# A change to a kernel

A Trainium2 kernel in Tile for eight cores. Each change is traced through the code before it is run; then its result is given, and at the end why.

## The inputs

From the reference program:

~~~python
kernel_name = 'mk_recurrent_d2_jaxref_r8_aeaab0'
~~~

The reference program's inputs, by name, type and shape, before any split over the cores:

~~~text
L0_attn_hidden_states: bfloat16 [2, 512, 256]
L0_attn_Wq: bfloat16 [256, 256]
L0_attn_Wk: bfloat16 [256, 64]
L0_attn_Wv: bfloat16 [256, 64]
L0_attn_Wo: bfloat16 [256, 256]
L0_ffn_w_gate_up: bfloat16 [2048, 256]
L0_ffn_w_down: bfloat16 [256, 1024]
L1_attn_W_in: bfloat16 [768, 256]
L1_attn_b_in: bfloat16 [768]
L1_attn_W_out: bfloat16 [256, 256]
L1_attn_b_out: bfloat16 [256]
L1_ffn_router_w: bfloat16 [256, 8]
L1_ffn_gate_w: bfloat16 [8, 256, 512]
L1_ffn_up_w: bfloat16 [8, 256, 512]
L1_ffn_down_w: bfloat16 [8, 512, 256]
~~~

## The kernel

This version passes the check below.

~~~python
import numpy as np
import ml_dtypes
from concourse import mybir
import concourse.bass as bass
BF = mybir.dt.bfloat16
F32 = mybir.dt.float32
F16 = mybir.dt.float16
U32 = mybir.dt.uint32
ALU = mybir.AluOpType
AX = mybir.AxisListType
ACTF = mybir.ActivationFunctionType
ENG = mybir.EngineType
THETA = 10000.0
def input_shard_spec():
    return {"L0_attn_hidden_states": ("core_a", None, None)}
def _tables():
    f0 = 1.0 / THETA ** (np.arange(0, 8, 2, dtype=np.float32) / 8.0)
    pos = np.arange(512, dtype=np.float32)
    ang = pos[:, None] * np.repeat(f0, 2)[None, :]
    sg8 = np.where(np.arange(8) % 2 == 0, -1.0, 1.0)[None, :]
    cs0 = np.concatenate([np.cos(ang), np.ones((512, 8)), np.sin(ang) * sg8], axis=1).astype(np.float32)
    f1 = 1.0 / THETA ** (np.arange(0, 128, 2, dtype=np.float32) / 128.0)
    a1 = pos[:, None] * np.repeat(f1, 2)[None, :]
    c1, s1 = np.cos(a1), np.sin(a1) * np.where(np.arange(128) % 2 == 0, -1.0, 1.0)[None, :]
    own = np.zeros((8, 128, 4 * 128 + 8), np.float32)
    for r in range(8):
        t = slice((r % 4) * 128, (r % 4) * 128 + 128)
        own[r, :, 0:128] = c1[t].T
        own[r, :, 128:256] = s1[t].T
        own[r, :, 256:384] = c1[t]
        own[r, :, 384:512] = s1[t]
        own[r, :, 512 + (r // 4) * 4: 516 + (r // 4) * 4] = 1.0
    cst = np.zeros((128, 128 + 8), np.float32)
    cst[:, 0:128] = np.eye(128)
    cst[:, 128:136] = np.arange(8)[None, :]
    bf = ml_dtypes.bfloat16
    return cs0, own.reshape(8 * 128, 520).astype(bf), cst.astype(bf)
def kernel(tc, ins, outs):
    nc = tc.nc
    V, A, G, T, S = nc.vector, nc.scalar, nc.gpsimd, nc.tensor, nc.sync
    cs0_np, own_np, cst_np = _tables()
    cs0_d = nc.inline_tensor(cs0_np, name="cs0_tab")
    own_d = nc.inline_tensor(own_np, name="own_tab")
    cst_d = nc.inline_tensor(cst_np, name="cst_tab")
    x = ins["L0_attn_hidden_states"][:, :, :].rearrange("b s d -> (b s) d")
    out = outs[0]
    with tc.sbuf_pool(name="c", bufs=1) as cp, tc.sbuf_pool(name="w", bufs=2) as wp, \
            tc.psum_pool(name="ps", bufs=1) as pp, \
            tc.manual_schedule(engines={ENG.PE, ENG.Activation, ENG.DVE, ENG.Pool, ENG.SP}):
        bank = {"S": 3, "T": 2, "mp": 1, "gu": 1, "ops": 1}
        def ps(tag, shape, dt=F32):
            return pp.tile(shape, dt, name=tag, tag=tag, bufs=bank[tag])
        xb = cp.tile([128, 4, 256], BF, name="xb")
        A.dma_start(out=xb[:], in_=x.rearrange("(a p) d -> p a d", p=128))
        xT = cp.tile([128, 2, 512], BF, name="xT")
        S.dma_start_transpose(out=xT[:], in_=x)
        wx = cp.tile([128, 2, 544], BF, name="wx")
        A.dma_start(out=wx[:, :, 0:64], in_=ins["L0_attn_Wk"].rearrange("(k p) c -> p k c", p=128))
        A.dma_start(out=wx[:, :, 64:128], in_=ins["L0_attn_Wv"].rearrange("(k p) c -> p k c", p=128))
        A.dma_start(out=wx[:, :, 160:416], in_=ins["L0_attn_Wq"].rearrange("(k p) c -> p k c", p=128))
        cst = cp.tile([128, 136], BF, name="cst")
        S.dma_start(out=cst[:], in_=cst_d[:, :])
        rpk = cp.tile([128, 4, 24], F32, name="rpk")
        S.dma_start(out=rpk[:], in_=cs0_d[:, :].rearrange("(a p) c -> p a c", p=128))
        wguT = cp.tile([128, 2, 2048], BF, name="wguT")
        wgu = ins["L0_ffn_w_gate_up"]
        for c in range(2):
            for g in (0, 1024):
                S.dma_start_transpose(out=wguT[:, :, g + c * 512:g + c * 512 + 512], in_=wgu[g + c * 512:g + c * 512 + 512, :])
        wdT = cp.tile([128, 8, 256], BF, name="wdT")
        S.dma_start_transpose(out=wdT[:], in_=ins["L0_ffn_w_down"][:, :])
        winT = cp.tile([128, 2, 768], BF, name="winT")
        S.dma_start_transpose(out=winT[:], in_=ins["L1_attn_W_in"][:, :])
        woT = cp.tile([128, 2, 256], BF, name="woT")
        S.dma_start_transpose(out=woT[:], in_=ins["L1_attn_W_out"][:, :])
        wo = cp.tile([128, 2, 256], BF, name="wo")
        S.dma_start(out=wo[:], in_=ins["L0_attn_Wo"].rearrange("(k p) c -> p k c", p=128))
        bpad = cp.tile([1, 1024 + 128], BF, name="bpad")
        S.dma_start(out=bpad[0:1, 0:768], in_=ins["L1_attn_b_in"].rearrange("(o n) -> o n", o=1))
        S.dma_start(out=bpad[0:1, 768:1024], in_=ins["L1_attn_b_out"].rearrange("(o n) -> o n", o=1))
        rw = cp.tile([128, 2, 8], BF, name="rw")
        S.dma_start(out=rw[:], in_=ins["L1_ffn_router_w"].rearrange("(k p) e -> p k e", p=128))
        pids = S.partition_id()
        own = cp.tile([128, 520], BF, name="own")
        S.dma_start(out=own[:], in_=own_d[bass.ds(pids * 128, 128), :])
        gw = [cp.tile([128, 2, 512], BF, name=f"gw{e}") for e in range(8)]
        uw = [cp.tile([128, 2, 512], BF, name=f"uw{e}") for e in range(8)]
        dw = [cp.tile([128, 4, 256], BF, name=f"dw{e}") for e in range(8)]
        for e in range(8):
            S.dma_start(out=gw[e][:], in_=ins["L1_ffn_gate_w"][e].rearrange("(k p) i -> p k i", p=128))
            S.dma_start(out=uw[e][:], in_=ins["L1_ffn_up_w"][e].rearrange("(k p) i -> p k i", p=128))
            S.dma_start(out=dw[e][:], in_=ins["L1_ffn_down_w"][e].rearrange("(k p) i -> p k i", p=128))
        pidp = T.partition_id()
        pidv = V.partition_id()
        idb = cst[:, 0:128]
        meanw = cp.tile([128, 128], BF, name="meanw")
        V.memset(meanw[:], 1.0 / 256)
        onesb = cp.tile([1, 128], BF, name="onesb")
        V.memset(onesb[:], 1.0)
        mhalf = cp.tile([128, 4], F32, name="mhalf")
        V.memset(mhalf[:], -0.5)
        kx = cp.tile([128, 16, 64], BF, name="kx")
        V.memset(kx[:], 0.0)
        V.memset(kx[:, :, 48:49], 1.0)
        qx = cp.tile([128, 2, 4, 2, 64], BF, name="qx")
        V.memset(qx[:], 0.0)
        negm = cp.tile([128, 8, 128], BF, name="negm")
        V.memset(negm[:], 0.0)
        ve = cp.tile([128, 4, 4, 33], BF, name="ve")
        V.memset(ve[:], 1.0)
        dum = cp.tile([128, 8], F32, name="dum")
        V.memset(dum[:], 0.0)
        A.activation(dum[:, 0:4], dum[:, 4:8], ACTF.Exp)
        for lo, n, b in ((128, 4, 0), (416, 16, 160)):
            src = wx[:, :, b:b + n * 16].rearrange("p k (h d) -> p k h d", d=16)
            dst = wx[:, :, lo:lo + n * 8].rearrange("p k (h d) -> p k h d", d=8)
            for o in range(2):
                for k in range(2):
                    G.tensor_copy(dst[:, k, :, o:8:2], src[:, k, :, 1 - o:8:2])
        ssq = cp.tile([128, 4], F32, name="ssq")
        for i in range(4):
            sqd = wp.tile([128, 256], BF, name="sqd")
            A.activation(sqd[:], xb[:, i, :], ACTF.Square, scale=1.0 / 16, accum_out=ssq[:, i:i + 1])
        mps = ps("gu", [128, 4])
        for i in range(4):
            for k in range(2):
                T.matmul(mps[:, i:i + 1], lhsT=xT[:, k, i * 128:(i + 1) * 128], rhs=meanw[:, 0:1], start=k == 0, stop=k == 1)
        csk = ps("S", [128, 160])
        csq = ps("S", [128, 384])
        for k in range(2):
            T.matmul(csk[:], lhsT=meanw[:], rhs=wx[:, k, 0:160], start=k == 0, stop=k == 1)
        kvp = [ps("T", [128, 2, 160]) for _ in range(2)]
        for i in range(4):
            for k in range(2):
                T.matmul(kvp[i // 2][:, i % 2, :], lhsT=xT[:, k, i * 128:(i + 1) * 128], rhs=wx[:, k, 0:160], start=k == 0, stop=k == 1)
        for k in range(2):
            T.matmul(csq[:], lhsT=meanw[:], rhs=wx[:, k, 160:544], start=k == 0, stop=k == 1)
        qps = ps("S", [128, 384])
        for k in range(2):
            T.matmul(qps[:], lhsT=xT[:, k, bass.ds((pidp % 4) * 128, 128)], rhs=wx[:, k, 160:544], start=k == 0, stop=k == 1)
        cs = cp.tile([128, 544], F32, name="cs")
        A.activation(cs[:, 0:160], csk[:], ACTF.Copy, scale=256.0)
        A.activation(cs[:, 160:544], csq[:], ACTF.Copy, scale=256.0)
        sc = cp.tile([128, 4, 2], F32, name="sc")
        V.tensor_scalar(out=sc[:, :, 1], in0=mps[:], scalar1=-1.0, scalar2=None, op0=ALU.mult)
        m2 = cp.tile([128, 4], F32, name="m2")
        V.scalar_tensor_tensor(out=m2[:], in0=sc[:, :, 1], scalar=-1.0, in1=sc[:, :, 1], op0=ALU.mult, op1=ALU.mult)
        var = cp.tile([128, 4], F32, name="var")
        V.scalar_tensor_tensor(out=var[:], in0=ssq[:], scalar=1e-5, in1=m2[:], op0=ALU.add, op1=ALU.add)
        G.tensor_tensor(out=sc[:, :, 0], in0=var[:], in1=mhalf[:], op=ALU.pow)
        kvu = cp.tile([128, 4, 160], F32, name="kvu")
        for i in range(4):
            V.scalar_tensor_tensor(out=kvu[:, i, :], in0=cs[:, 0:160], scalar=sc[:, i, 1:2], in1=kvp[i // 2][:, i % 2, :], op0=ALU.mult, op1=ALU.add)
        so = cp.tile([128, 2], F32, name="so")
        own_v = pidv % 4
        V.tensor_copy(so[:].unsqueeze(1), sc[:, bass.ds(own_v, 1), :])
        qu = cp.tile([128, 384], F32, name="qu")
        V.scalar_tensor_tensor(out=qu[:], in0=cs[:, 160:544], scalar=so[:, 1:2], in1=qps[:], op0=ALU.mult, op1=ALU.add)
        rk = cp.tile([128, 4, 24], F32, name="rk")
        V.tensor_tensor(out=rk[:], in0=rpk[:], in1=sc[:, :, 0:1].broadcast_to([128, 4, 24]), op=ALU.mult)
        rq = cp.tile([128, 24], F32, name="rq")
        V.tensor_scalar(out=rq[:].unsqueeze(1), in0=rk[:, bass.ds(own_v, 1), :], scalar1=0.25, scalar2=None, op0=ALU.mult)
        kn = cp.tile([128, 4, 4, 16], F32, name="kn")
        ks = cp.tile([128, 4, 4, 8], F32, name="ks")
        V.tensor_tensor(out=kn[:], in0=kvu[:, :, 0:64].rearrange("p t (v d) -> p t v d", d=16), in1=rk[:, :, 0:16].unsqueeze(2).broadcast_to([128, 4, 4, 16]), op=ALU.mult)
        V.tensor_tensor(out=ks[:], in0=kvu[:, :, 128:160].rearrange("p t (v d) -> p t v d", d=8), in1=rk[:, :, 16:24].unsqueeze(2).broadcast_to([128, 4, 4, 8]), op=ALU.mult)
        V.tensor_tensor(out=kn[:, :, :, 0:8], in0=kn[:, :, :, 0:8], in1=ks[:], op=ALU.add)
        knf = kn[:].rearrange("p t v d -> p (t v) d")
        A.copy(kx[:, :, 0:32].rearrange("p a (r d) -> p a r d", r=2), knf.unsqueeze(2).broadcast_to([128, 16, 2, 16]))
        qn = cp.tile([128, 16, 16], F32, name="qn")
        qs = cp.tile([128, 16, 8], F32, name="qs")
        V.tensor_tensor(out=qn[:], in0=qu[:, 0:256].rearrange("p (h d) -> p h d", d=16), in1=rq[:, 0:16].unsqueeze(1).broadcast_to([128, 16, 16]), op=ALU.mult)
        V.tensor_tensor(out=qs[:], in0=qu[:, 256:384].rearrange("p (h d) -> p h d", d=8), in1=rq[:, 16:24].unsqueeze(1).broadcast_to([128, 16, 8]), op=ALU.mult)
        V.tensor_tensor(out=qn[:, :, 0:8], in0=qn[:, :, 0:8], in1=qs[:], op=ALU.add)
        qxf = qx[:].rearrange("p a j u c -> p (a j) (u c)")
        qv = [qn[:, vp * 8:vp * 8 + 8, :].rearrange("p (u j) d -> p j u d", u=2) for vp in range(2)]
        for vp in range(2):
            A.copy(qx[:, vp, :, :, 0:16], qv[vp])
            A.copy(qx[:, vp, :, :, 32:48], qv[vp])
        V.tensor_tensor(out=kx[:, :, 32:48], in0=knf, in1=kx[:, :, 0:16], op=ALU.subtract)
        for vp in range(2):
            V.tensor_tensor(out=qx[:, vp, :, :, 16:32], in0=qv[vp], in1=qx[:, vp, :, :, 0:16], op=ALU.subtract)
        xo = cp.tile([128, 256], BF, name="xo")
        V.tensor_copy(xo[:].unsqueeze(1), xb[:, bass.ds(own_v, 1), :])
        xn = cp.tile([128, 256], F32, name="xn")
        xh = cp.tile([128, 2, 256], BF, name="xh")
        V.tensor_scalar(out=xn[:], in0=xo[:], scalar1=so[:, 1:2], scalar2=so[:, 0:1], op0=ALU.add, op1=ALU.mult)
        G.tensor_copy(xh[:, 0, :], xn[:])
        G.tensor_tensor(out=xh[:, 1, :], in0=xn[:], in1=xh[:, 0, :], op=ALU.subtract)
        vn = cp.tile([128, 4, 64], F32, name="vn")
        G.tensor_tensor(out=vn[:], in0=kvu[:, :, 64:128], in1=sc[:, :, 0:1].broadcast_to([128, 4, 64]), op=ALU.mult)
        vv = vn[:].rearrange("p t (v d) -> p t v d", v=4)
        G.tensor_copy(ve[:, :, :, 0:16], vv)
        G.tensor_tensor(out=ve[:, :, :, 16:32], in0=vv, in1=ve[:, :, :, 0:16], op=ALU.subtract)
        kT = cp.tile([128, 2, 512], BF, name="kT")
        kxf = kx[:].rearrange("p (t v) c -> p t (v c)", v=4)
        qT = cp.tile([128, 8, 128], BF, name="qT")
        for vp in range(2):
            ktp = ps("T", [128, 512], BF)
            for t in range(4):
                T.transpose(ktp[:, t * 128:(t + 1) * 128], kxf[:, t, vp * 128:(vp + 1) * 128], idb)
            A.copy(kT[:, vp, :], ktp[:])
            qtp = ps("mp" if vp else "gu", [128, 4, 128], BF)
            for j in range(4):
                T.transpose(qtp[:, j, :], qxf[:, vp * 4 + j, :], idb)
            (V.tensor_copy if vp == 0 else A.copy)(qT[:, vp * 4:vp * 4 + 4, :], qtp[:])
        xhp = ps("ops", [128, 4, 128], BF)
        for u in range(2):
            for k in range(2):
                T.transpose(xhp[:, u * 2 + k, :], xh[:, u, k * 128:(k + 1) * 128], idb)
        xhT = cp.tile([128, 4, 128], BF, name="xhT")
        A.copy(xhT[:], xhp[:])
        q2 = cp.tile([128, 8, 128], BF, name="q2")
        atT = cp.tile([128, 2, 2, 128], BF, name="atT")
        rc = cp.tile([128, 16], F32, name="rc")
        af = cp.tile([128, 16, 16], F32, name="af")
        ah = cp.tile([128, 2, 2, 128], BF, name="ah")
        h0 = cp.tile([128, 2, 8, 128], BF, name="h0")
        sS, opsT, pT = {}, {}, {}
        def strip(u):
            return slice(64 * u, 64 * u + 64)
        def Smm(w, u):
            if w > 7:
                return
            sS[w, u] = ps("S", [128, 512])
            T.matmul(sS[w, u][:], lhsT=qT[strip(u), w, :], rhs=kT[strip(u), w // 4, :], start=True, stop=True, tile_position=(64 * u, 0))
        def mx(w, u):
            if w > 7:
                return
            V.tensor_reduce(out=negm[:, w, 64 * u + 48:64 * u + 49], in_=sS[w, u][:], axis=AX.X, op=ALU.max, negate=True)
        def aug(w):
            if w > 7:
                return
            mp = ps("mp", [128, 128])
            T.matmul(mp[:], lhsT=idb, rhs=qT[:, w, :], start=True, stop=False)
            T.matmul(mp[:], lhsT=negm[:, w, :], rhs=idb, start=False, stop=True)
            A.copy(q2[:, w, :], mp[:])
        def st(w, u):
            sp = ps("T", [128, 4, 128])
            for t in range(4):
                T.matmul(sp[:, t, :], lhsT=kT[strip(u), w // 4, t * 128:(t + 1) * 128], rhs=q2[strip(u), w, :], start=True, stop=True, tile_position=(64 * u, 0))
            pT[w, u] = wp.tile([128, 4, 128], F16, name="pT", tag="pT", bufs=5)
            A.activation(pT[w, u][:], sp[:], ACTF.Exp)
        def pv(w, u):
            if w < 0:
                return
            vp, j = w // 4, w % 4
            if j == 0 and u == 0:
                opsT[vp] = ps("ops", [128, 8, 33])
            for t in range(4):
                T.matmul(opsT[vp][:, u * 4 + j, :], lhsT=pT[w, u][:, t, :], rhs=ve[:, t, vp * 2 + u, :], start=t == 0, stop=t == 3)
        def norm(vp):
            o = opsT[vp]
            hs = slice(vp * 8, vp * 8 + 8)
            V.reciprocal(rc[:, hs], o[:, :, 32])
            V.tensor_reduce(out=af[:, hs, :], in_=o[:, :, 0:32].rearrange("p h (s d) -> p h d s", s=2), axis=AX.X, op=ALU.add)
            V.tensor_tensor(out=af[:, hs, :], in0=af[:, hs, :], in1=rc[:, hs].unsqueeze(2).broadcast_to([128, 8, 16]), op=ALU.mult)
            avf = af[:, hs, :].rearrange("p h d -> p (h d)")
            E = V if vp else G
            E.tensor_copy(ah[:, vp, 0, :], avf)
            E.tensor_tensor(out=ah[:, vp, 1, :], in0=avf, in1=ah[:, vp, 0, :], op=ALU.subtract)
        def normT(vp):
            tp = ps("mp", [128, 2, 128], BF)
            for u in range(2):
                T.transpose(tp[:, u, :], ah[:, vp, u, :], idb)
            (V.tensor_copy if vp else A.copy)(atT[:, vp], tp[:])
        gu = {}
        def ffn_mm(n):
            c, m = divmod(n, 16)
            if m == 0:
                gu[c] = ps("gu", [128, 4, 128])
            s, u = divmod(m, 4)
            o = (s // 2) * 1024 + (c * 2 + s % 2) * 128
            T.matmul(gu[c][:, s, :], lhsT=wguT[:, u % 2, o:o + 128], rhs=xhT[:, u, :], start=u == 0, stop=u == 3)
        def ffn_act(c):
            th = wp.tile([128, 2, 128], F32, name="th")
            A.activation(th[:], gu[c][:, 0:2, :], ACTF.Tanh, scale=0.5)
            gs = wp.tile([128, 2, 128], F32, name="gs")
            A.copy(gs[:], gu[c][:, 0:2, :])
            V.scalar_tensor_tensor(out=th[:], in0=th[:], scalar=1.0, in1=gu[c][:, 2:4, :], op0=ALU.add, op1=ALU.mult)
            hf = wp.tile([128, 2, 128], F32, name="hf")
            G.tensor_tensor(out=hf[:], in0=th[:], in1=gs[:], op=ALU.mult)
            cc = slice(c * 2, c * 2 + 2)
            G.tensor_copy(h0[:, 0, cc, :], hf[:])
            G.tensor_tensor(out=h0[:, 1, cc, :], in0=hf[:], in1=h0[:, 0, cc, :], op=ALU.subtract)
        f0 = [None]
        def down(c):
            if c == 0:
                f0[0] = ps("gu", [128, 256])
            for b in (c * 2, c * 2 + 1):
                for u in range(2):
                    T.matmul(f0[0][:], lhsT=h0[:, u, b, :], rhs=wdT[:, b, :], start=u + b == 0, stop=u == 1 and b == 7)
        Smm(0, 0)
        Smm(0, 1)
        Smm(1, 0)
        mx(0, 0)
        Smm(1, 1)
        mx(0, 1)
        aug(0)
        Smm(2, 0)
        nf, fill = 0, (4, 12, 8, 8, 8, 8, 16, 0)
        for w in range(8):
            mx(w + 1, 0)
            st(w, 0)
            Smm(w + 2, 1)
            pv(w - 1, 0)
            pv(w - 1, 1)
            done = []
            for _ in range(fill[w]):
                ffn_mm(nf)
                nf += 1
                if nf % 16 == 0:
                    done.append(nf // 16 - 1)
            if w == 4:
                norm(0)
            if w == 6:
                normT(0)
                s0 = None
            mx(w + 1, 1)
            aug(w + 1)
            Smm(w + 3, 0)
            st(w, 1)
            for c in done:
                ffn_act(c)
            if w == 7:
                for c in range(3):
                    down(c)
        A.activation(dum[:, 0:4], dum[:, 4:8], ACTF.Silu)
        pv(7, 0)
        pv(7, 1)
        norm(1)
        down(3)
        s0 = ps("S", [128, 256])
        for u in range(2):
            T.matmul(s0[:], lhsT=atT[:, 0, u, :], rhs=wo[:, 0, :], start=u == 0, stop=False)
        g0 = cp.tile([128, 256], F32, name="g0")
        A.activation(g0[:], f0[0][:], ACTF.Silu, scale=0.5)
        normT(1)
        for u in range(2):
            T.matmul(s0[:], lhsT=atT[:, 1, u, :], rhs=wo[:, 1, :], start=False, stop=u == 1)
        x1 = cp.tile([128, 256], F32, name="x1")
        V.tensor_tensor(out=x1[:], in0=s0[:], in1=g0[:], op=ALU.mult)
        V.tensor_tensor(out=x1[:], in0=x1[:], in1=xo[:], op=ALU.add)
        st1 = cp.tile([128, 6], F32, name="st1")
        mv1 = cp.tile([128, 2], F32, name="mv1")
        rs1 = cp.tile([128, 1], F32, name="rs1")
        V.bn_stats(out=st1[:], in_=x1[:])
        V.bn_aggr(out=mv1[:], in_=st1[:])
        V.tensor_scalar(out=rs1[:], in0=mv1[:, 1:2], scalar1=1e-5, scalar2=None, op0=ALU.add)
        G.tensor_tensor(out=rs1[:], in0=rs1[:], in1=mhalf[:, 0:1], op=ALU.pow)
        xn1 = cp.tile([128, 256], BF, name="xn1")
        V.tensor_scalar(out=xn1[:], in0=x1[:], scalar1=mv1[:, 0:1], scalar2=rs1[:], op0=ALU.subtract, op1=ALU.mult)
        t1 = ps("mp", [128, 2, 128], BF)
        for k in range(2):
            T.transpose(t1[:, k, :], xn1[:, k * 128:(k + 1) * 128], idb)
        x1T = cp.tile([128, 2, 128], BF, name="x1T")
        A.copy(x1T[:], t1[:])
        xnf = cp.tile([128, 256], F32, name="xnf")
        V.tensor_scalar(out=xnf[:], in0=x1[:], scalar1=mv1[:, 0:1], scalar2=rs1[:], op0=ALU.subtract, op1=ALU.mult)
        xl1 = cp.tile([128, 256], BF, name="xl1")
        V.tensor_tensor(out=xl1[:], in0=xnf[:], in1=xn1[:], op=ALU.subtract)
        l1T = cp.tile([128, 2, 128], BF, name="l1T")
        acc = cp.tile([128, 256], F32, name="acc")
        mk = cp.tile([128, 8], F32, name="mk")
        gps, ups, hhs = {}, {}, {}
        def GU(e):
            gps[e], ups[e] = ps("S", [128, 4, 128]), ps("T", [128, 4, 128])
            for p, w in ((gps[e], gw[e]), (ups[e], uw[e])):
                for b in range(4):
                    for k in range(2):
                        T.matmul(p[:, b, :], lhsT=w[:, k, b * 128:(b + 1) * 128], rhs=x1T[:, k, :], start=k == 0, stop=k == 1)
            sg = wp.tile([128, 4, 128], BF, name="sg1")
            A.activation(sg[:], gps[e][:], ACTF.Silu)
            hhs[e] = wp.tile([128, 4, 128], BF, name="hh")
            V.tensor_tensor(out=hhs[e][:], in0=ups[e][:], in1=sg[:], op=ALU.mult)
        dop = {}
        def D(e):
            dop[e] = ps("gu" if e % 2 else "mp", [128, 256])
            for b in range(4):
                T.matmul(dop[e][:], lhsT=hhs[e][:, b, :], rhs=dw[e][:, b, :], start=b == 0, stop=b == 3)
        def ACC(e):
            if e == 0:
                V.tensor_scalar(out=acc[:], in0=dop[e][:], scalar1=mk[:, 0:1], scalar2=None, op0=ALU.mult)
            else:
                V.scalar_tensor_tensor(out=acc[:], in0=dop[e][:], scalar=mk[:, e:e + 1], in1=acc[:], op0=ALU.mult, op1=ALU.add)
        GU(0)
        t2 = ps("mp", [128, 2, 128], BF)
        for k in range(2):
            T.transpose(t2[:, k, :], xl1[:, k * 128:(k + 1) * 128], idb)
        V.tensor_copy(l1T[:], t2[:])
        kv = ps("ops", [128, 512])
        for k in range(2):
            T.matmul(kv[:], lhsT=x1T[:, k, :], rhs=winT[:, k, 256:768], start=k == 0, stop=False)
        T.matmul(kv[:], lhsT=onesb[:], rhs=bpad[0:1, 256:768], start=False, stop=True)
        lg = ps("gu", [128, 8])
        for u, z in enumerate((x1T, l1T)):
            for k in range(2):
                T.matmul(lg[:], lhsT=z[:, k, :], rhs=rw[:, k, :], start=u + k == 0, stop=u + k == 2)
        lgs = cp.tile([128, 8], F32, name="lgs")
        V.tensor_copy(lgs[:], lg[:])
        mxv = cp.tile([128, 8], F32, name="mxv")
        V.max(out=mxv[:], in_=lgs[:])
        mi = cp.tile([128, 8], U32, name="mi")
        V.max_index(out=mi[:], in_max=mxv[:], in_values=lgs[:])
        mif = cp.tile([128, 1], F32, name="mif")
        V.tensor_copy(mif[:], mi[:, 0:1])
        pr = cp.tile([128, 1], F32, name="pr")
        A.activation(pr[:], mxv[:, 0:1], ACTF.Tanh, scale=0.5)
        ksq = cp.tile([128, 256], BF, name="ksq")
        ss = cp.tile([128, 1], F32, name="ss")
        A.activation(ksq[:], kv[:, 0:256], ACTF.Square, accum_out=ss[:])
        vt = cp.tile([128, 256], BF, name="vt")
        A.copy(vt[:], kv[:, 256:512])
        wb = cp.tile([128, 1], BF, name="wb")
        G.tensor_scalar(out=ss[:], in0=ss[:], scalar1=1e-24, scalar2=None, op0=ALU.max)
        G.tensor_tensor(out=wb[:], in0=ss[:], in1=mhalf[:, 0:1], op=ALU.pow)
        GU(1)
        V.tensor_scalar(out=pr[:], in0=pr[:], scalar1=0.5, scalar2=0.5, op0=ALU.mult, op1=ALU.add)
        V.tensor_scalar(out=mk[:], in0=cst[:, 128:136], scalar1=mif[:], scalar2=pr[:], op0=ALU.is_equal, op1=ALU.mult)
        D(0)
        vs = cp.tile([128, 128], BF, name="vs")
        vc = cp.tile([128, 128], BF, name="vc")
        G.tensor_tensor(out=vs[:], in0=vt[:, 0:128], in1=own[:, 384:512], op=ALU.mult)
        G.tensor_tensor(out=vc[:], in0=vt[:, 0:128], in1=own[:, 256:384], op=ALU.mult)
        p1 = cp.tile([128, 256], BF, name="p1")
        p2 = cp.tile([128, 128], BF, name="p2")
        ACC(0)
        V.tensor_tensor(out=p1[:, 128:256], in0=kv[:, 128:256], in1=vt[:, 128:256], op=ALU.mult)
        V.tensor_tensor(out=p2[:, 0:128:2], in0=kv[:, 1:128:2], in1=vs[:, 0:128:2], op=ALU.mult)
        V.tensor_tensor(out=p2[:, 1:128:2], in0=kv[:, 0:128:2], in1=vs[:, 1:128:2], op=ALU.mult)
        V.tensor_tensor(out=p1[:, 0:128], in0=kv[:, 0:128], in1=vc[:], op=ALU.mult)
        GU(2)
        aps = ps("ops", [128, 2])
        T.matmul(aps[:, 0:1], lhsT=p1[:, 0:128], rhs=wb[:], start=True, stop=False)
        T.matmul(aps[:, 0:1], lhsT=p2[:], rhs=wb[:], start=False, stop=True)
        T.matmul(aps[:, 1:2], lhsT=p1[:, 128:256], rhs=wb[:], start=True, stop=True)
        D(1)
        am = cp.tile([128, 2], F32, name="am")
        V.tensor_copy(am[:], aps[:])
        ACC(1)
        aall = cp.tile([128, 8, 2], F32, name="aall")
        with tc.collective(replica_groups=[list(range(8))], shared_outs=[aall[:]], sems=1) as cc:
            (recv,) = cc.sems
            inc = cc.remote_dma_broadcast_einops(aall[:], am[:], remote_sem=recv, repeat="R p f -> S p R f")
            cc.wait_inc(recv, inc, acquire=[aall[:]])
        wqs = cp.tile([128, 2, 128], BF, name="wqs")
        G.tensor_copy(wqs[:, :, 0:128:2], winT[:, :, 1:128:2])
        G.tensor_copy(wqs[:, :, 1:128:2], winT[:, :, 0:128:2])
        G.tensor_copy(bpad[0:1, 1024:1152:2], bpad[0:1, 1:128:2])
        G.tensor_copy(bpad[0:1, 1025:1152:2], bpad[0:1, 0:128:2])
        GU(3)
        D(2)
        ACC(2)
        GU(4)
        D(3)
        ACC(3)
        qq = ps("S", [128, 3, 128])
        for i, (w, b) in enumerate(((lambda k: winT[:, k, 0:128], bpad[0:1, 0:128]), (lambda k: winT[:, k, 128:256], bpad[0:1, 128:256]), (lambda k: wqs[:, k, :], bpad[0:1, 1024:1152]))):
            for k in range(2):
                T.matmul(qq[:, i, :], lhsT=w(k), rhs=x1T[:, k, :], start=k == 0, stop=False)
            T.matmul(qq[:, i, :], lhsT=b, rhs=onesb[:], start=False, stop=True)
        qr = cp.tile([128, 2, 128], BF, name="qr")
        qt = cp.tile([128, 2, 128], BF, name="qt")
        V.tensor_tensor(out=qt[:, 0, :], in0=qq[:, 0, :], in1=own[:, 0:128], op=ALU.mult)
        V.tensor_tensor(out=qt[:, 1, :], in0=qq[:, 2, :], in1=own[:, 128:256], op=ALU.mult)
        A.copy(qr[:, 1, :], qq[:, 1, :])
        V.tensor_tensor(out=qr[:, 0, :], in0=qt[:, 0, :], in1=qt[:, 1, :], op=ALU.add)
        GU(5)
        D(4)
        ACC(4)
        GU(6)
        D(5)
        ACC(5)
        asum = cp.tile([128, 2], F32, name="asum")
        atmp = cp.tile([128, 8, 2], F32, name="atmp")
        V.tensor_tensor(out=atmp[:], in0=aall[:], in1=own[:, 512:520].unsqueeze(2).broadcast_to([128, 8, 2]), op=ALU.mult)
        V.tensor_reduce(out=asum[:], in_=atmp[:].rearrange("p r f -> p f r"), axis=AX.X, op=ALU.add)
        qa = cp.tile([128, 2, 128], BF, name="qa")
        for k in range(2):
            V.tensor_scalar(out=qa[:, k, :], in0=qr[:, k, :], scalar1=asum[:, k:k + 1], scalar2=None, op0=ALU.mult)
        GU(7)
        D(6)
        ACC(6)
        yp = ps("ops", [128, 256])
        T.matmul(yp[:], lhsT=idb, rhs=xn1[:], start=True, stop=False)
        T.matmul(yp[:], lhsT=onesb[:], rhs=bpad[0:1, 768:1024], start=False, stop=False)
        for k in range(2):
            T.matmul(yp[:], lhsT=qa[:, k, :], rhs=woT[:, k, :], start=False, stop=k == 1)
        D(7)
        ACC(7)
        g1 = cp.tile([128, 256], F32, name="g1")
        A.activation(g1[:], acc[:], ACTF.Silu)
        fin = cp.tile([128, 256], F32, name="fin")
        V.tensor_tensor(out=fin[:], in0=yp[:], in1=g1[:], op=ALU.mult)
        res = cp.tile([128, 256], BF, name="res")
        V.tensor_tensor(out=res[:], in0=fin[:], in1=x1[:], op=ALU.add)
        every = cp.tile([128, 8, 256], BF, name="every")
        with tc.collective(replica_groups=[list(range(8))], shared_outs=[every[:]], sems=1) as cc:
            (recv,) = cc.sems
            inc = cc.remote_dma_broadcast_einops(every[:], res[:], remote_sem=recv, repeat="R p f -> S p R f")
            cc.wait_inc(recv, inc, acquire=[every[:]])
        S.dma_start(out=out.rearrange("b s d -> (b s) d").rearrange("(r p) f -> p r f", p=128), in_=every[:])
~~~

## The check

Each version is built for the chip and then run in the instruction-level simulator with its race detector on. The run must end, and the outputs must be finite and agree with the reference within bounds. A version can fail by a data race, a semaphore race, a deadlock, NaN or inf, wrong values, a read of memory that it has not written, or a refusal by the build. The simulator fills memory that was never written with NaN and refuses most reads of bytes that still belong to an earlier tile. Tile gives a tile its slot at its first write; tiles of one tag take their slots in the order in which the code first writes them, while other ready work may be reordered; a deadlock over slots is found when the kernel is built. The race detector takes semaphore waits and drains, with what follows from them, as order. Queue order serves between TensorE's matmuls and transposes, except in the row-tile case below; on another engine it does not order a compute instruction's write after an earlier compute instruction's read, whatever the distance. It also counts as data races, when nothing orders them, two engines on one PSUM bank and 32-partition quadrant, reads included; two matmuls from different row tiles of one tiling mode into one bank and quadrant; and two Pool instructions in which different Q7 cores both read or both write the same 16 partitions, the cores being counted from each operand's start partition. A wait on an engine's compute instruction covers its earlier compute instructions. Most reads of SBUF or PSUM bytes last written under another tensor's name are refused, padding included.

## Change 1, to the kernel above

~~~diff
--- before.py
+++ after.py
@@ -47,17 +47,18 @@
     with tc.sbuf_pool(name="c", bufs=1) as cp, tc.sbuf_pool(name="w", bufs=2) as wp, \
             tc.psum_pool(name="ps", bufs=1) as pp, \
             tc.manual_schedule(engines={ENG.PE, ENG.Activation, ENG.DVE, ENG.Pool, ENG.SP}):
-        bank = {"S": 3, "T": 2, "mp": 1, "gu": 1, "ops": 1}
+        bank = {"S": 3, "T": 2, "gu": 2, "mo": 1}
         def ps(tag, shape, dt=F32):
             return pp.tile(shape, dt, name=tag, tag=tag, bufs=bank[tag])
         xb = cp.tile([128, 4, 256], BF, name="xb")
-        A.dma_start(out=xb[:], in_=x.rearrange("(a p) d -> p a d", p=128))
+        S.dma_start(out=xb[:], in_=x.rearrange("(a p) d -> p a d", p=128))
         xT = cp.tile([128, 2, 512], BF, name="xT")
         S.dma_start_transpose(out=xT[:], in_=x)
-        wx = cp.tile([128, 2, 544], BF, name="wx")
-        A.dma_start(out=wx[:, :, 0:64], in_=ins["L0_attn_Wk"].rearrange("(k p) c -> p k c", p=128))
-        A.dma_start(out=wx[:, :, 64:128], in_=ins["L0_attn_Wv"].rearrange("(k p) c -> p k c", p=128))
-        A.dma_start(out=wx[:, :, 160:416], in_=ins["L0_attn_Wq"].rearrange("(k p) c -> p k c", p=128))
+        wkv = cp.tile([128, 2, 160], BF, name="wkv")
+        wq = cp.tile([128, 2, 384], BF, name="wq")
+        A.dma_start(out=wkv[:, :, 0:64], in_=ins["L0_attn_Wk"].rearrange("(k p) c -> p k c", p=128))
+        A.dma_start(out=wkv[:, :, 96:160], in_=ins["L0_attn_Wv"].rearrange("(k p) c -> p k c", p=128))
+        A.dma_start(out=wq[:, :, 0:256], in_=ins["L0_attn_Wq"].rearrange("(k p) c -> p k c", p=128))
         cst = cp.tile([128, 136], BF, name="cst")
         S.dma_start(out=cst[:], in_=cst_d[:, :])
         rpk = cp.tile([128, 4, 24], F32, name="rpk")
@@ -95,6 +96,8 @@
         idb = cst[:, 0:128]
         meanw = cp.tile([128, 128], BF, name="meanw")
         V.memset(meanw[:], 1.0 / 256)
+        zz = cp.tile([128, 512], BF, name="zz")
+        V.memset(zz[:], 0.0)
         onesb = cp.tile([1, 128], BF, name="onesb")
         V.memset(onesb[:], 1.0)
         mhalf = cp.tile([128, 4], F32, name="mhalf")
@@ -111,16 +114,23 @@
         dum = cp.tile([128, 8], F32, name="dum")
         V.memset(dum[:], 0.0)
         A.activation(dum[:, 0:4], dum[:, 4:8], ACTF.Exp)
-        for lo, n, b in ((128, 4, 0), (416, 16, 160)):
-            src = wx[:, :, b:b + n * 16].rearrange("p k (h d) -> p k h d", d=16)
-            dst = wx[:, :, lo:lo + n * 8].rearrange("p k (h d) -> p k h d", d=8)
+        warm = ps("T", [128, 512])
+        for _ in range(6):
+            T.matmul(warm[:], lhsT=meanw[:], rhs=zz[:], start=True, stop=True)
+        for w, lo, n in ((wkv, 64, 4), (wq, 256, 16)):
             for o in range(2):
-                for k in range(2):
-                    G.tensor_copy(dst[:, k, :, o:8:2], src[:, k, :, 1 - o:8:2])
+                G.tensor_copy(w[:, :, lo + o:lo + n * 8:2].rearrange("p k (h d) -> p k h d", d=4),
+                              w[:, :, 0:n * 16].rearrange("p k (h d) -> p k h d", d=16)[:, :, :, 1 - o:8:2])
         ssq = cp.tile([128, 4], F32, name="ssq")
         for i in range(4):
-            sqd = wp.tile([128, 256], BF, name="sqd")
-            A.activation(sqd[:], xb[:, i, :], ACTF.Square, scale=1.0 / 16, accum_out=ssq[:, i:i + 1])
+            sqd = wp.tile([128, 256], BF, name=f"sqd{i % 2}")
+            if i % 2:
+                A.activation(sqd[:], xb[:, i, :], ACTF.Square, scale=1.0 / 16, accum_out=ssq[:, i:i + 1])
+            else:
+                V.scalar_tensor_tensor(out=sqd[:], in0=xb[:, i, :], scalar=1.0 / 256, in1=xb[:, i, :], op0=ALU.mult, op1=ALU.mult, accum_out=ssq[:, i:i + 1])
+        own_v = pidv % 4
+        xo = cp.tile([128, 256], BF, name="xo")
+        V.tensor_copy(xo[:].unsqueeze(1), xb[:, bass.ds(own_v, 1), :])
         mps = ps("gu", [128, 4])
         for i in range(4):
             for k in range(2):
@@ -128,88 +138,103 @@
         csk = ps("S", [128, 160])
         csq = ps("S", [128, 384])
         for k in range(2):
-            T.matmul(csk[:], lhsT=meanw[:], rhs=wx[:, k, 0:160], start=k == 0, stop=k == 1)
+            T.matmul(csk[:], lhsT=meanw[:], rhs=wkv[:, k, :], start=k == 0, stop=k == 1)
         kvp = [ps("T", [128, 2, 160]) for _ in range(2)]
         for i in range(4):
             for k in range(2):
-                T.matmul(kvp[i // 2][:, i % 2, :], lhsT=xT[:, k, i * 128:(i + 1) * 128], rhs=wx[:, k, 0:160], start=k == 0, stop=k == 1)
-        for k in range(2):
-            T.matmul(csq[:], lhsT=meanw[:], rhs=wx[:, k, 160:544], start=k == 0, stop=k == 1)
+                T.matmul(kvp[i // 2][:, i % 2, :], lhsT=xT[:, k, i * 128:(i + 1) * 128], rhs=wkv[:, k, :], start=k == 0, stop=k == 1)
+        for k in range(2):
+            T.matmul(csq[:], lhsT=meanw[:], rhs=wq[:, k, :], start=k == 0, stop=k == 1)
         qps = ps("S", [128, 384])
         for k in range(2):
-            T.matmul(qps[:], lhsT=xT[:, k, bass.ds((pidp % 4) * 128, 128)], rhs=wx[:, k, 160:544], start=k == 0, stop=k == 1)
-        cs = cp.tile([128, 544], F32, name="cs")
-        A.activation(cs[:, 0:160], csk[:], ACTF.Copy, scale=256.0)
-        A.activation(cs[:, 160:544], csq[:], ACTF.Copy, scale=256.0)
+            T.matmul(qps[:], lhsT=xT[:, k, bass.ds((pidp % 4) * 128, 128)], rhs=wq[:, k, :], start=k == 0, stop=k == 1)
+        warm = ps("mo", [128, 512])
+        for _ in range(8):
+            T.matmul(warm[:], lhsT=meanw[:], rhs=zz[:], start=True, stop=True)
+        cs = cp.tile([128, 160], F32, name="cs")
+        A.activation(cs[:], csk[:], ACTF.Copy, scale=256.0)
+        cq = cp.tile([128, 384], F32, name="cq")
+        A.activation(cq[:], csq[:], ACTF.Copy, scale=256.0)
         sc = cp.tile([128, 4, 2], F32, name="sc")
-        V.tensor_scalar(out=sc[:, :, 1], in0=mps[:], scalar1=-1.0, scalar2=None, op0=ALU.mult)
+        nm = cp.tile([128, 4], F32, name="nm")
+        V.tensor_scalar(out=nm[:], in0=mps[:], scalar1=-1.0, scalar2=None, op0=ALU.mult)
         m2 = cp.tile([128, 4], F32, name="m2")
-        V.scalar_tensor_tensor(out=m2[:], in0=sc[:, :, 1], scalar=-1.0, in1=sc[:, :, 1], op0=ALU.mult, op1=ALU.mult)
+        V.scalar_tensor_tensor(out=m2[:], in0=nm[:], scalar=-1.0, in1=nm[:], op0=ALU.mult, op1=ALU.mult)
         var = cp.tile([128, 4], F32, name="var")
         V.scalar_tensor_tensor(out=var[:], in0=ssq[:], scalar=1e-5, in1=m2[:], op0=ALU.add, op1=ALU.add)
-        G.tensor_tensor(out=sc[:, :, 0], in0=var[:], in1=mhalf[:], op=ALU.pow)
+        rs = cp.tile([128, 4], F32, name="rs")
+        G.tensor_tensor(out=rs[:], in0=var[:], in1=mhalf[:], op=ALU.pow)
+        nmo = cp.tile([128, 1], F32, name="nmo")
+        V.tensor_copy(nmo[:], nm[:, bass.ds(own_v, 1)])
         kvu = cp.tile([128, 4, 160], F32, name="kvu")
+        def fold(i, c0, c1):
+            V.scalar_tensor_tensor(out=kvu[:, i, c0:c1], in0=cs[:, c0:c1], scalar=nm[:, i:i + 1], in1=kvp[i // 2][:, i % 2, c0:c1], op0=ALU.mult, op1=ALU.add)
         for i in range(4):
-            V.scalar_tensor_tensor(out=kvu[:, i, :], in0=cs[:, 0:160], scalar=sc[:, i, 1:2], in1=kvp[i // 2][:, i % 2, :], op0=ALU.mult, op1=ALU.add)
-        so = cp.tile([128, 2], F32, name="so")
-        own_v = pidv % 4
-        V.tensor_copy(so[:].unsqueeze(1), sc[:, bass.ds(own_v, 1), :])
+            fold(i, 0, 96)
         qu = cp.tile([128, 384], F32, name="qu")
-        V.scalar_tensor_tensor(out=qu[:], in0=cs[:, 160:544], scalar=so[:, 1:2], in1=qps[:], op0=ALU.mult, op1=ALU.add)
+        V.scalar_tensor_tensor(out=qu[:], in0=cq[:], scalar=nmo[:], in1=qps[:], op0=ALU.mult, op1=ALU.add)
         rk = cp.tile([128, 4, 24], F32, name="rk")
-        V.tensor_tensor(out=rk[:], in0=rpk[:], in1=sc[:, :, 0:1].broadcast_to([128, 4, 24]), op=ALU.mult)
+        V.tensor_tensor(out=rk[:], in0=rpk[:], in1=rs[:].unsqueeze(2).broadcast_to([128, 4, 24]), op=ALU.mult)
         rq = cp.tile([128, 24], F32, name="rq")
         V.tensor_scalar(out=rq[:].unsqueeze(1), in0=rk[:, bass.ds(own_v, 1), :], scalar1=0.25, scalar2=None, op0=ALU.mult)
+        rso = cp.tile([128, 1], F32, name="rso")
+        V.tensor_copy(rso[:], rs[:, bass.ds(own_v, 1)])
         kn = cp.tile([128, 4, 4, 16], F32, name="kn")
         ks = cp.tile([128, 4, 4, 8], F32, name="ks")
         V.tensor_tensor(out=kn[:], in0=kvu[:, :, 0:64].rearrange("p t (v d) -> p t v d", d=16), in1=rk[:, :, 0:16].unsqueeze(2).broadcast_to([128, 4, 4, 16]), op=ALU.mult)
-        V.tensor_tensor(out=ks[:], in0=kvu[:, :, 128:160].rearrange("p t (v d) -> p t v d", d=8), in1=rk[:, :, 16:24].unsqueeze(2).broadcast_to([128, 4, 4, 8]), op=ALU.mult)
-        V.tensor_tensor(out=kn[:, :, :, 0:8], in0=kn[:, :, :, 0:8], in1=ks[:], op=ALU.add)
-        knf = kn[:].rearrange("p t v d -> p (t v) d")
-        A.copy(kx[:, :, 0:32].rearrange("p a (r d) -> p a r d", r=2), knf.unsqueeze(2).broadcast_to([128, 16, 2, 16]))
+        V.tensor_tensor(out=ks[:], in0=kvu[:, :, 64:96].rearrange("p t (v d) -> p t v d", d=8), in1=rk[:, :, 16:24].unsqueeze(2).broadcast_to([128, 4, 4, 8]), op=ALU.mult)
         qn = cp.tile([128, 16, 16], F32, name="qn")
         qs = cp.tile([128, 16, 8], F32, name="qs")
         V.tensor_tensor(out=qn[:], in0=qu[:, 0:256].rearrange("p (h d) -> p h d", d=16), in1=rq[:, 0:16].unsqueeze(1).broadcast_to([128, 16, 16]), op=ALU.mult)
+        V.tensor_tensor(out=kn[:, :, :, 0:8], in0=kn[:, :, :, 0:8], in1=ks[:], op=ALU.add)
         V.tensor_tensor(out=qs[:], in0=qu[:, 256:384].rearrange("p (h d) -> p h d", d=8), in1=rq[:, 16:24].unsqueeze(1).broadcast_to([128, 16, 8]), op=ALU.mult)
-        V.tensor_tensor(out=qn[:, :, 0:8], in0=qn[:, :, 0:8], in1=qs[:], op=ALU.add)
+        knf = kn[:].rearrange("p t v d -> p (t v) d")
         qxf = qx[:].rearrange("p a j u c -> p (a j) (u c)")
         qv = [qn[:, vp * 8:vp * 8 + 8, :].rearrange("p (u j) d -> p j u d", u=2) for vp in range(2)]
+        A.copy(kx[:, :, 0:16], knf)
+        V.tensor_tensor(out=qn[:, :, 0:8], in0=qn[:, :, 0:8], in1=qs[:], op=ALU.add)
+        V.tensor_tensor(out=kx[:, :, 32:48], in0=knf, in1=kx[:, :, 0:16], op=ALU.subtract)
+        A.copy(kx[:, :, 16:32], knf)
         for vp in range(2):
             A.copy(qx[:, vp, :, :, 0:16], qv[vp])
             A.copy(qx[:, vp, :, :, 32:48], qv[vp])
-        V.tensor_tensor(out=kx[:, :, 32:48], in0=knf, in1=kx[:, :, 0:16], op=ALU.subtract)
-        for vp in range(2):
             V.tensor_tensor(out=qx[:, vp, :, :, 16:32], in0=qv[vp], in1=qx[:, vp, :, :, 0:16], op=ALU.subtract)
-        xo = cp.tile([128, 256], BF, name="xo")
-        V.tensor_copy(xo[:].unsqueeze(1), xb[:, bass.ds(own_v, 1), :])
         xn = cp.tile([128, 256], F32, name="xn")
         xh = cp.tile([128, 2, 256], BF, name="xh")
-        V.tensor_scalar(out=xn[:], in0=xo[:], scalar1=so[:, 1:2], scalar2=so[:, 0:1], op0=ALU.add, op1=ALU.mult)
+        G.tensor_scalar(out=xn[:], in0=xo[:], scalar1=nmo[:], scalar2=rso[:], op0=ALU.add, op1=ALU.mult)
         G.tensor_copy(xh[:, 0, :], xn[:])
         G.tensor_tensor(out=xh[:, 1, :], in0=xn[:], in1=xh[:, 0, :], op=ALU.subtract)
         vn = cp.tile([128, 4, 64], F32, name="vn")
-        G.tensor_tensor(out=vn[:], in0=kvu[:, :, 64:128], in1=sc[:, :, 0:1].broadcast_to([128, 4, 64]), op=ALU.mult)
         vv = vn[:].rearrange("p t (v d) -> p t v d", v=4)
-        G.tensor_copy(ve[:, :, :, 0:16], vv)
-        G.tensor_tensor(out=ve[:, :, :, 16:32], in0=vv, in1=ve[:, :, :, 0:16], op=ALU.subtract)
+        def values():
+            for i in range(4):
+                fold(i, 96, 160)
+            G.tensor_tensor(out=vn[:], in0=kvu[:, :, 96:160], in1=rs[:].unsqueeze(2).broadcast_to([128, 4, 64]), op=ALU.mult)
+            G.tensor_copy(ve[:, :, :, 0:16], vv)
+            G.tensor_tensor(out=ve[:, :, :, 16:32], in0=vv, in1=ve[:, :, :, 0:16], op=ALU.subtract)
         kT = cp.tile([128, 2, 512], BF, name="kT")
         kxf = kx[:].rearrange("p (t v) c -> p t (v c)", v=4)
         qT = cp.tile([128, 8, 128], BF, name="qT")
+        ktp = [ps("S", [128, 512], BF) for _ in range(2)]
+        qtp = [ps("gu", [128, 4, 128], BF) for _ in range(2)]
         for vp in range(2):
-            ktp = ps("T", [128, 512], BF)
             for t in range(4):
-                T.transpose(ktp[:, t * 128:(t + 1) * 128], kxf[:, t, vp * 128:(vp + 1) * 128], idb)
-            A.copy(kT[:, vp, :], ktp[:])
-            qtp = ps("mp" if vp else "gu", [128, 4, 128], BF)
+                T.transpose(ktp[vp][:, t * 128:(t + 1) * 128], kxf[:, t, vp * 128:(vp + 1) * 128], idb)
+        for vp in range(2):
+            A.copy(kT[:, vp, :], ktp[vp][:])
             for j in range(4):
-                T.transpose(qtp[:, j, :], qxf[:, vp * 4 + j, :], idb)
-            (V.tensor_copy if vp == 0 else A.copy)(qT[:, vp * 4:vp * 4 + 4, :], qtp[:])
-        xhp = ps("ops", [128, 4, 128], BF)
-        for u in range(2):
-            for k in range(2):
-                T.transpose(xhp[:, u * 2 + k, :], xh[:, u, k * 128:(k + 1) * 128], idb)
+                T.transpose(qtp[vp][:, j, :], qxf[:, vp * 4 + j, :], idb)
+            if vp == 0:
+                V.tensor_copy(qT[:, 0:4, :], qtp[0][:])
+                values()
         xhT = cp.tile([128, 4, 128], BF, name="xhT")
-        A.copy(xhT[:], xhp[:])
+        def late():
+            A.copy(qT[:, 4:8, :], qtp[1][:])
+            xhp = ps("gu", [128, 4, 128], BF)
+            for u in range(2):
+                for k in range(2):
+                    T.transpose(xhp[:, u * 2 + k, :], xh[:, u, k * 128:(k + 1) * 128], idb)
+            A.copy(xhT[:], xhp[:])
         q2 = cp.tile([128, 8, 128], BF, name="q2")
         atT = cp.tile([128, 2, 2, 128], BF, name="atT")
         rc = cp.tile([128, 16], F32, name="rc")
@@ -219,6 +244,7 @@
         sS, opsT, pT = {}, {}, {}
         def strip(u):
             return slice(64 * u, 64 * u + 64)
+        mo = [None]
         def Smm(w, u):
             if w > 7:
                 return
@@ -231,10 +257,12 @@
         def aug(w):
             if w > 7:
                 return
-            mp = ps("mp", [128, 128])
-            T.matmul(mp[:], lhsT=idb, rhs=qT[:, w, :], start=True, stop=False)
-            T.matmul(mp[:], lhsT=negm[:, w, :], rhs=idb, start=False, stop=True)
-            A.copy(q2[:, w, :], mp[:])
+            if mo[0] is None:
+                mo[0] = ps("mo", [128, 512])
+            mp = mo[0][:, 384:512]
+            T.matmul(mp, lhsT=idb, rhs=qT[:, w, :], start=True, stop=False)
+            T.matmul(mp, lhsT=negm[:, w, :], rhs=idb, start=False, stop=True)
+            A.copy(q2[:, w, :], mp)
         def st(w, u):
             sp = ps("T", [128, 4, 128])
             for t in range(4):
@@ -246,7 +274,7 @@
                 return
             vp, j = w // 4, w % 4
             if j == 0 and u == 0:
-                opsT[vp] = ps("ops", [128, 8, 33])
+                opsT[vp] = mo[0][:, 0:264].rearrange("p (h c) -> p h c", c=33)
             for t in range(4):
                 T.matmul(opsT[vp][:, u * 4 + j, :], lhsT=pT[w, u][:, t, :], rhs=ve[:, t, vp * 2 + u, :], start=t == 0, stop=t == 3)
         def norm(vp):
@@ -260,11 +288,11 @@
             E.tensor_copy(ah[:, vp, 0, :], avf)
             E.tensor_tensor(out=ah[:, vp, 1, :], in0=avf, in1=ah[:, vp, 0, :], op=ALU.subtract)
         def normT(vp):
-            tp = ps("mp", [128, 2, 128], BF)
+            tp = ps("S", [128, 2, 128], BF)
             for u in range(2):
                 T.transpose(tp[:, u, :], ah[:, vp, u, :], idb)
             (V.tensor_copy if vp else A.copy)(atT[:, vp], tp[:])
-        gu = {}
+        gu, ths, gss = {}, {}, {}
         def ffn_mm(n):
             c, m = divmod(n, 16)
             if m == 0:
@@ -273,10 +301,12 @@
             o = (s // 2) * 1024 + (c * 2 + s % 2) * 128
             T.matmul(gu[c][:, s, :], lhsT=wguT[:, u % 2, o:o + 128], rhs=xhT[:, u, :], start=u == 0, stop=u == 3)
         def ffn_act(c):
-            th = wp.tile([128, 2, 128], F32, name="th")
-            A.activation(th[:], gu[c][:, 0:2, :], ACTF.Tanh, scale=0.5)
-            gs = wp.tile([128, 2, 128], F32, name="gs")
-            A.copy(gs[:], gu[c][:, 0:2, :])
+            ths[c] = wp.tile([128, 2, 128], F32, name="th")
+            A.activation(ths[c][:], gu[c][:, 0:2, :], ACTF.Tanh, scale=0.5)
+            gss[c] = wp.tile([128, 2, 128], F32, name="gs")
+            A.copy(gss[c][:], gu[c][:, 0:2, :])
+        def ffn_mul(c):
+            th, gs = ths[c], gss[c]
             V.scalar_tensor_tensor(out=th[:], in0=th[:], scalar=1.0, in1=gu[c][:, 2:4, :], op0=ALU.add, op1=ALU.mult)
             hf = wp.tile([128, 2, 128], F32, name="hf")
             G.tensor_tensor(out=hf[:], in0=th[:], in1=gs[:], op=ALU.mult)
@@ -298,13 +328,20 @@
         mx(0, 1)
         aug(0)
         Smm(2, 0)
-        nf, fill = 0, (4, 12, 8, 8, 8, 8, 16, 0)
+        nf, fill = 0, (8, 8, 12, 12, 12, 12, 0, 0)
+        done, mul = [], []
+        late()
         for w in range(8):
             mx(w + 1, 0)
             st(w, 0)
             Smm(w + 2, 1)
             pv(w - 1, 0)
             pv(w - 1, 1)
+            for c in mul:
+                ffn_mul(c)
+            mul = done
+            for c in done:
+                ffn_act(c)
             done = []
             for _ in range(fill[w]):
                 ffn_mm(nf)
@@ -315,16 +352,14 @@
                 norm(0)
             if w == 6:
                 normT(0)
-                s0 = None
+                down(0)
+                down(1)
+            if w == 7:
+                down(2)
             mx(w + 1, 1)
             aug(w + 1)
             Smm(w + 3, 0)
             st(w, 1)
-            for c in done:
-                ffn_act(c)
-            if w == 7:
-                for c in range(3):
-                    down(c)
         A.activation(dum[:, 0:4], dum[:, 4:8], ACTF.Silu)
         pv(7, 0)
         pv(7, 1)
@@ -350,7 +385,7 @@
         G.tensor_tensor(out=rs1[:], in0=rs1[:], in1=mhalf[:, 0:1], op=ALU.pow)
         xn1 = cp.tile([128, 256], BF, name="xn1")
         V.tensor_scalar(out=xn1[:], in0=x1[:], scalar1=mv1[:, 0:1], scalar2=rs1[:], op0=ALU.subtract, op1=ALU.mult)
-        t1 = ps("mp", [128, 2, 128], BF)
+        t1 = ps("gu", [128, 2, 128], BF)
         for k in range(2):
             T.transpose(t1[:, k, :], xn1[:, k * 128:(k + 1) * 128], idb)
         x1T = cp.tile([128, 2, 128], BF, name="x1T")
@@ -375,7 +410,7 @@
             V.tensor_tensor(out=hhs[e][:], in0=ups[e][:], in1=sg[:], op=ALU.mult)
         dop = {}
         def D(e):
-            dop[e] = ps("gu" if e % 2 else "mp", [128, 256])
+            dop[e] = ps("gu", [128, 256])
             for b in range(4):
                 T.matmul(dop[e][:], lhsT=hhs[e][:, b, :], rhs=dw[e][:, b, :], start=b == 0, stop=b == 3)
         def ACC(e):
@@ -384,11 +419,11 @@
             else:
                 V.scalar_tensor_tensor(out=acc[:], in0=dop[e][:], scalar=mk[:, e:e + 1], in1=acc[:], op0=ALU.mult, op1=ALU.add)
         GU(0)
-        t2 = ps("mp", [128, 2, 128], BF)
+        t2 = ps("gu", [128, 2, 128], BF)
         for k in range(2):
             T.transpose(t2[:, k, :], xl1[:, k * 128:(k + 1) * 128], idb)
         V.tensor_copy(l1T[:], t2[:])
-        kv = ps("ops", [128, 512])
+        kv = ps("mo", [128, 512])
         for k in range(2):
             T.matmul(kv[:], lhsT=x1T[:, k, :], rhs=winT[:, k, 256:768], start=k == 0, stop=False)
         T.matmul(kv[:], lhsT=onesb[:], rhs=bpad[0:1, 256:768], start=False, stop=True)
@@ -430,7 +465,7 @@
         V.tensor_tensor(out=p2[:, 1:128:2], in0=kv[:, 0:128:2], in1=vs[:, 1:128:2], op=ALU.mult)
         V.tensor_tensor(out=p1[:, 0:128], in0=kv[:, 0:128], in1=vc[:], op=ALU.mult)
         GU(2)
-        aps = ps("ops", [128, 2])
+        aps = ps("mo", [128, 2])
         T.matmul(aps[:, 0:1], lhsT=p1[:, 0:128], rhs=wb[:], start=True, stop=False)
         T.matmul(aps[:, 0:1], lhsT=p2[:], rhs=wb[:], start=False, stop=True)
         T.matmul(aps[:, 1:2], lhsT=p1[:, 128:256], rhs=wb[:], start=True, stop=True)
@@ -481,7 +516,7 @@
         GU(7)
         D(6)
         ACC(6)
-        yp = ps("ops", [128, 256])
+        yp = ps("mo", [128, 256])
         T.matmul(yp[:], lhsT=idb, rhs=xn1[:], start=True, stop=False)
         T.matmul(yp[:], lhsT=onesb[:], rhs=bpad[0:1, 768:1024], start=False, stop=False)
         for k in range(2):
~~~

### Trace

1. Hunks in order.
 - `bank` becomes S 3, T 2, gu 2, mo 1; "mp" and "ops" go.
 - The `xb` load moves to S. `wx` splits into `wkv` (k 0:64, swapped k 64:96, v 96:160) and `wq`.
 - `zz`, six warm matmuls on "T" and eight on "mo" are added.
 - The pair-swap copies on Pool lose their k loop.
 - `ssq` is split between DVE and ACT. `sc`/`so` become `nm`, `rs`, `nmo`, `rso`. `xo` moves up.
 - `fold` is split in two, its v half inside `values()`. `xn` moves to Pool.
 - `ktp` uses "S" and `qtp`/`xhp` use "gu". `late()` holds the second qT copy and xhp.
 - `aug` and `opsT` share `mo[0]`, columns 384:512 and 0:264.
 - `normT` uses "S". `ffn_act` splits off `ffn_mul`; `fill` and the `down` calls move.
 - t1, t2 and `D` use "gu"; kv, aps and yp use "mo".

2. PSUM size: 3+2+2+1 = 8 banks, and the widest tile, `[128, 512]` F32, is 2 KiB. This fits.

3. Are all bytes of `wkv` and `wq` written before the matmuls? For wkv, o=0 writes 64:96:2, 16 columns as h=4, d=4, from source positions 1,3,5,7; o=1 writes 65:96:2 from 0,2,4,6. For wq, lo=256 and n=16 give 64 columns per o. With the DMAs, 160 and 384 columns are complete. The readers match: `kvu[:, :, 64:96]` for ks and 96:160 for vn. Each operand has partition plus three free dims, the rank of `G.tensor_copy(ve[:, :, :, 0:16], vv)`.

4. Is `ssq` the same quantity? ACT sums (x/16)²; DVE sums (x/256)·x. These agree if `accum_out` on `scalar_tensor_tensor` sums. The Trainium skill describes accumulator outputs as existing but does not say which operation combines them for this instruction. The printed lines do not settle it; a small doubt stays.

5. New names. `nm` comes from mps, `rs` from Pool's pow; `nmo` and `rso` copy one column each at `own_v`, now defined before `xo`. `G.tensor_scalar(out=xn...)` has only SBUF operands, so Pool's lack of PSUM access does not bite. `fold` reads PSUM on DVE, with one PSUM tensor input each.

6. "T": warm, kvp0, kvp1, then st(0,0). kvp1 takes warm's slot after matmuls that nothing reads, in TensorE order. st(0,0) needs kvp0 free, whose last readers are the folds in `values()`, earlier in the code and fed by nothing after st. No cycle.

7. "S": csk, csq, qps, ktp0, ktp1, Smm(0,0), (0,1), (1,0), (1,1), (2,0). ktp0 follows the `cs` read, ktp1 the `cq` read, Smm(0,0) the `qu` read, Smm(0,1) the first kT copy, Smm(1,1) mx(0,0). In the loop at w=0, mx(1,0) frees the slot for Smm(2,1) and mx(1,1) the slot for Smm(3,0). At w=6 normT(0) follows Smm(7,1) and takes the slot of (6,1), read at w=5. After the loop, s0 and normT(1) take those of (7,0) and (7,1). Each earlier reader stands earlier in code.

8. "mo": can ACT's `A.copy(q2[:, w, :], mp)` meet `pv` writing columns 0:264 of that bank? Both are views of one tile, and the bank tracker serializes two engines on one bank of a tensor, so pv waits for the copy. What about two readers, DVE in norm(0) and ACT? aug(4)'s copy (w=3) precedes pv(3) on TensorE, which precedes norm(0); aug(5)'s matmul waits for norm(0), and its copy follows that. The reads are ordered through TensorE.

9. Do the start flags harm sums in the shared bank? The Trainium skill says `first_mm` clears bits over the bank, not data, so only an open group suffers. aug's two matmuls are adjacent and each pv group is four adjacent matmuls; none is open when another starts. pv(4,0) at w=5 overwrites norm(0)'s bytes, read at w=4.

10. "gu": mps, qtp0, qtp1, xhp, gu0..gu3, f0, t1. qtp1 takes mps's slot, xhp qtp0's, gu0 qtp1's, gu1 xhp's; every last reader is in earlier code. fill gives n ranges 0–7, 8–15, 16–27, 28–39, 40–51, 52–63. done is [0] after w=1, so act(0) is at w=2 and ffn_mul(0) at w=3. gu2 starts at n=32 in w=3, after ffn_mul(0). Good.

11. gu3 starts at n=48, in w=4. Its slot belongs to gu1, completed at n=31 in w=3; act(1) is in w=4 but `ffn_mul(1)`, which reads `gu[c][:, 2:4, :]`, comes in w=5. TensorE therefore waits for a DVE instruction later in the code. Does a cycle close? DVE must first do norm(0), mx(5,1) and mx(6,0). norm(0) needs pv(3), before the fill in w=4; mx(5,1) needs Smm(5,1), issued at w=3; mx(6,0) needs Smm(6,0), issued at w=3. mx(6,0) writes `negm[:, 6, 48]`, disjoint from the row 5 that aug(5) reads. ffn_mul(1) also needs act(1), which sits on ACT behind the Exp of st(4,0), earlier on TensorE. th and gs have two slots, and c=1 takes the second. Nothing needed lies behind n=48, so the wait resolves; TensorE merely stalls.

12. The rest of "gu": f0 at w=6 takes gu2's slot after ffn_mul(2), earlier in w=6. down(2) at w=7 reads h0 written in w=6, and down(3) follows ffn_mul(3) at w=7. t1 takes gu3's slot, t2 follows g0, lg follows the x1T copy, D(0) follows the l1T copy, D(1) follows lgs, D(2) follows ACC(0). All stand in order.

13. `late()` writes qT 4:8 before Smm(4,0) at w=1 and aug(4) at w=3; Smm(0..2) use columns 0:4. xhT is written before ffn_mm(0). kv on "mo" follows norm(1), the last reader of `mo[0]`.

14. Weighing: the riskiest new access is gu3's first write, closed by mx(5,1) and mx(6,0) reading Smm results from w=3; the shared mo bank closes by the tracker and TensorE's order. What remains is how the builder treats a wait on later code and the accumulator form in step 4. The forecast is a pass, with a slot deadlock as the main alternative.

Verdict before the run: it passes the check (chance of passing: 70 in 100).

### Result

The version passed the check.

## Why change 1 passed

A near version deadlocked:

~~~text
concourse.bass_interp.DeadlockException: Deadlock detected!
Tile mo_356 (needed by I-381, InstMatmult from kernel.py::236) is waiting for a slot of tag 'mo' (without tag= or offset=, a tile's tag is its name) of pool 'ps' (bufs=1); all of that tag's slots are held by mo_374.
If the tiles on a line above must be live at the same time, raise bufs= for their tag or give some of them another tag.
Core 0, ins I-382, InstMatmult from kernel.py::236 deadlocked waiting for instruction I-381, InstMatmult from kernel.py::236 to start in instruction I-382
[cut]
~~~

From that version to this one:

~~~diff
--- before.py
+++ after.py
@@ -228,8 +228,8 @@
                 V.tensor_copy(qT[:, 0:4, :], qtp[0][:])
                 values()
-        xhp = ps("mo", [128, 4, 128], BF)
         xhT = cp.tile([128, 4, 128], BF, name="xhT")
         def late():
             A.copy(qT[:, 4:8, :], qtp[1][:])
+            xhp = ps("gu", [128, 4, 128], BF)
             for u in range(2):
                 for k in range(2):
~~~

The riskiest place is the tag of `xhp`. `mo[0]` takes the only "mo" slot (`"mo": 1`) at its first write, in `aug(0)`. Every `aug` and `pv` then uses it as `mo[0][:, 384:512]` and `mo[0][:, 0:264]`. Its last reader is `norm(1)`, after `pv(7, 1)`.

The transposes into `xhp` are issued in `late()`, after `aug(0)` and before the loop. A "mo" tile there would need a slot that frees only after later TensorE work queued behind those transposes. Here `late()` takes `xhp = ps("gu", [128, 4, 128], BF)` instead. In the order mps, qtp0, qtp1, xhp over two slots, `xhp` gets qtp0's. Its last reader, `V.tensor_copy(qT[:, 0:4, :], qtp[0][:])`, stands earlier and waits for nothing behind `xhp`.

The near version had `xhp = ps("mo", ...)` above `late()`. Its message says mo_356 waits while mo_374 holds every "mo" slot. The message names no variable, but it places the waiting matmul at `kernel.py::236`, which by the hunk header is the `T.transpose(xhp[...])` line; so mo_356 is `xhp`. The holder mo_374 is `mo[0]`, the only "mo" tile first written between the warm-up tile and `xhp`; its higher number fits its later `tile()` call. The earlier call gave no earlier slot. The stated Tile rule decides this: a tile gets its slot at its first write, and one tag's tiles are first written in code order.

On a chip. No chip run of this version is shown, and a pass in the simulator leaves that open.

The trace in hindsight. The forecast was right. Step 10 decided it: "qtp1 takes mps's slot, xhp qtp0's", with the last readers in earlier code. In the near version `xhp` depended on the release of `mo[0]` instead. The trace never asked what a `xhp` on "mo" would do, since this version has none.

Recounted: the fill ranges end at n = 7, 15, 27, 39, 51 and 63, and n=48 does fall in w=4.

The pass settles, for the build and simulator only, step 4's doubt about `accum_out` on `scalar_tensor_tensor` and step 14's doubt about the builder's treatment of a wait on later code. Step 4 was left open rather than guessed.

To carry over. When several PSUM tags are merged into a one-slot tag holding a long-lived tile, list that tag's tiles by first write rather than by `tile()` call, and check that no other tile's first write falls between the long-lived tile's first write and its last reader.
